# A change to a kernel

A Trainium2 kernel in raw Bass. Each change is traced through the code before it is run; then its result is given, and at the end why.

## The inputs

From the reference program:

~~~python
kernel_name = 'mk_adaln_d1_jaxref_r4_5ee368'
~~~

The reference program's inputs, by name, type and shape:

~~~text
L0_attn_x: float32 [4, 512, 512]
L0_attn_wq: float32 [512, 3072]
L0_attn_wkv_a: float32 [512, 192]
L0_attn_wkv_b: float32 [128, 4096]
L0_attn_wo: float32 [2048, 512]
L0_ffn_wa: float32 [512, 16]
L0_ffn_rg: float32 [16, 512, 256]
L0_ffn_rgb: float32 [16, 256]
L0_ffn_rw1: float32 [16, 512, 256]
L0_ffn_rb1: float32 [16, 256]
L0_ffn_rw2: float32 [16, 256, 512]
L0_ffn_rb2: float32 [16, 512]
L0_ffn_sg: float32 [2, 512, 256]
L0_ffn_sgb: float32 [2, 256]
L0_ffn_sw1: float32 [2, 512, 256]
L0_ffn_sb1: float32 [2, 256]
L0_ffn_sw2: float32 [2, 256, 512]
L0_ffn_sb2: float32 [2, 512]
L0_c: float32 [4, 512]
L0_wmod: float32 [512, 3072]
~~~

## The kernel

This version passes the check below. Parts that the changes do not touch are left out, as marked.

~~~python
from contextlib import ExitStack
import numpy as np
import concourse.bass as bass
from concourse import mybir
ALU = mybir.AluOpType
ACT = mybir.ActivationFunctionType
AX = mybir.AxisListType
F32 = mybir.dt.float32
F32R = mybir.dt.float32r
BF16 = mybir.dt.bfloat16
I32 = mybir.dt.int32
U32 = mybir.dt.uint32
B, S, D = 4, 512, 512
H, NOPE, ROPE, VD, LORA = 16, 128, 64, 128, 128
E, SH, F = 16, 2, 256
P = 128
DC = D // P
# ... lines 18 to 24 left out
HALF = ROPE // 2
# ... lines 26 to 31 left out
    def __init__(self, eng, sem, base=0):
        self.eng, self.sem, self.base, self.n = eng, sem, base, 0
# ... lines 34 to 39 left out
class Kernel:
    def __init__(self, nc, ctx, ins, out):
# ... lines 42 to 51 left out
        self.qpe_d = d("qpe_d", [B, H * HALF // P, P, P // HALF, S], F32)
# ... lines 53 to 60 left out
        self.ident = self.sb("ident", [P, P], F32)
    def sb(self, name, shape, dt, ctx=None):
        return (ctx or self.ctx).enter_context(self.nc.sbuf_tensor(name, shape, dt))
    def ps(self, name, shape, dt, ctx):
        return ctx.enter_context(self.nc.psum_tensor(name, shape, dt))
    def sem(self, name):
        self.sems.append(self.nc.alloc_semaphore(name=name))
        return self.sems[-1]
# ... lines 69 to 73 left out
def split3(nc, out, pairs):
    last = None
    for n, (sh, sl, mh, ml) in enumerate(pairs):
# ... lines 77 to 80 left out
class Front:
    def __init__(self, K, ctx):
# ... lines 83 to 90 left out
        self.csT = sb("f_csT", [P, DC, B], F32)
        self.x_in, self.t_in = [K.sem("p_x_in0"), K.sem("p_x_in1")], K.sem("p_t_in")
        self.pch, self.dch, self.step_v = K.sem("p_pch"), K.sem("p_dch"), K.sem("p_step_v")
        self.var_ok, self.rstd_ok, self.x_n = K.sem("p_var_ok"), K.sem("p_rstd_ok"), K.sem("p_x_n")
# ... lines 95 to 107 left out
    def norm(self, nc, dve, b, x):
        dve.wait_ge(self.rstd_ok, b + 1)
        for t in range(TB):
            m = nc.vector.tensor_scalar(x[:, t], x[:, t], self.mv[:, t, 0:1], self.rs[:, t:t + 1], ALU.subtract, ALU.mult)
        m.then_inc(self.x_n, 1)
# ... lines 113 to 115 left out
class Batch:
# ... lines 117 to 129 left out
        self.K = K
# ... lines 131 to 133 left out
    def load_q(self, sp, g, u):
        sp.dma_start(self.qpe[:, u].bitcast(F32), self.K.qpe_d.rearrange("b g (h r) k n -> (b g h) (r k) n", r=HALF)[bass.ds(g, 1)]
                     .rearrange("a p n -> p (a n)")).then_inc(self.q_in[u], 16)
    def raw(self, sp, b, e, q, shared):
        g_, w_, d_ = ("sg", "sw1", "sw2") if shared else ("rg", "rw1", "rw2")
        one = bass.ds(e, 1)
        row = slice(q * P, (q + 1) * P)
        f_, o = slice(q // 2 * P, (q // 2 + 1) * P), q % 2 * (D // 2)
        ins = self.K.ins
        for n, src in enumerate((ins["L0_ffn_" + g_][one, row, :], ins["L0_ffn_" + w_][one, row, :],
# ... lines 144 to 151 left out
    def latents_stored(self, eng):
        eng.wait_ge(self.out_k, 16 * (P // HALF + 1) * B)
        eng.wait_ge(self.out_c, 16 * B)
class Weights:
    def __init__(self, K, ctx):
        sb = lambda n, s, d: K.sb(n, s, d, ctx)
        self.spare = sb("w_spare", [P, DC, 2, S], F32)
        self.hl = sb("w_hl", [P, 2, 2, D], F32R)
        self.ml = sb("w_ml", [P, 2, 2, D], F32R)
        self.wq = sb("w_wq", [P, 2, DC, P], F32)
        self.wo = sb("w_wo", [P, 2, D], F32)
        self.wkv = sb("w_wkv", [P, 2, KVD], F32)
        self.wqT = sb("w_wqT", [P, D], F32)
        self.kvT = sb("w_kvT", [P, KVD], F32)
        self.wm = sb("w_wm", [P, 2, DC, D], F32)
        self.mrow = sb("w_mrow", [B, 2, D], F32)
        self.msgn = sb("w_msgn", [B, D], F32)
def stage_front(K, N, X, A, W, modcol):
    nc = K.nc
    NQ = H * ROPE
    NC = LORA + ROPE
    GH = P // HALF
    NG = H // GH
    KST = 16 * (GH + 1)
    FEW = B - 1
    assert NG == TB == DC == 4 and ROPE + ROPE == P and 1 + FEW * (NG + 1) == H
    batch = lambda f: (f + 1) % B
    head_l = lambda b: 1 + b * (NG + 1)
    head_g = lambda b, g: head_l(b) + 1 + g
    MODS = {(0, 1): 2, (0, 3): 3}
    CHUNKS = {0: [0], 1: [1], 2: [2, 3], 3: []}
    with ExitStack() as ctx:
        sb = lambda n, s, d: K.sb(n, s, d, ctx)
        wpe = sb("p_wpe", [P, DC, 2, NG, 2, P], F32R)
        wc = sb("p_wc", [P, DC, 2, 2 * P], F32R)
        mc = sb("p_mc", [P, 2, 2, DC], F32)
        hT = [sb("p_hT", [P, DC, 2, S], F32R), A.hT[:, 0]]
        ck_ = sb("p_ck", [P, 2, 2, S], F32R)
        cr_ = sb("p_cr", [P, TB, 2, P], F32R)
        qs = sb("p_qs", [P, 2, 4, S], F32R)
        xs = [X.x0, N.x]
        hf = N.acc[:, 0:2]
        cf = N.acc[:, 2]
        kr = N.acc[:, 3]
        qc = N.t[:, :, :].rearrange("p (a b) n -> p a b n", a=2)
        qr = N.h[:, :, :].rearrange("p (a b) n -> p a b n", a=2)
        tab = N.rows
        cs, csg = N.t[0:B, 0], N.t[0:B, 1]
        maskf = N.acc[:, 3, 0:P]
        ck = lambda b, n: A.cT[:, 0] if b == FEW and n == 0 else ck_[:, n]
        cr = lambda b: cr_ if b < FEW else A.cv
        wcst = N.h[:, :, :].rearrange("p a n -> p (a n)")[:, 0:DC * NC].rearrange("p (c n) -> p c n", c=DC)
        wst = qs[:, :, :, :].bitcast(F32).rearrange("p a b n -> p (a b n)").rearrange("p (c n) -> p c n", c=DC)
        px = K.ps("p_px", [P, 2, S], F32, ctx)
        pc = K.ps("p_pc", [P, 2, S], F32, ctx)
# ... lines 207 to 213 stand in the diff
        k_rd, k_rot, k_hi, k_lo = K.sem("p_k_rd"), K.sem("p_k_rot"), K.sem("p_k_hi"), K.sem("p_k_lo")
        qp, q_rd, rot, q_hi, q_lo = K.sem("p_qp"), K.sem("p_q_rd"), K.sem("p_rot"), K.sem("p_q_hi"), K.sem("p_q_lo")
        ct, r_hi, r_lo = K.sem("p_ct"), K.sem("p_r_hi"), K.sem("p_r_lo")
        out_h, out_q, out_k, out_c = A.out_h, A.out_q, A.out_k, A.out_c
# ... lines 218 to 224 stand in the diff
        in_s, out_s = [K.sem("w_in0"), K.sem("w_in1")], A.out_s
        tr, ev, mm, s_hi, s_lo = K.sem("w_tr"), K.sem("w_ev"), K.sem("w_mm"), K.sem("w_hi"), K.sem("w_lo")
        def store_q(sp, b, g):
            sp.wait_ge(q_lo, b * NG + g + 1)
            sp.dma_start(K.qpe_d[batch(b), g].rearrange("p k n -> p (k n)"),
                         qs[:, g % 2].rearrange("p k n -> p (k n)").bitcast(F32)).then_inc(out_q[g % 2], 16)
        def sync(sp, late):
            def load_x(b):
                sp.dma_start(xs[b % 2][:, :, :], K.ins["L0_attn_x"][batch(b)].rearrange("(t p) n -> p t n", p=P)).then_inc(X.x_in[b % 2], 16)
            def load(h):
                u = h % 2
                sp.dma_start(W.wq[:, u], K.ins["L0_attn_wq"].rearrange("(c p) n -> p c n", p=P)[
                    :, :, h * QD:h * QD + NOPE]).then_inc(in_s[u], 16)
                sp.dma_start(W.wkv[:, u], K.ins["L0_attn_wkv_b"][:, h * KVD:(h + 1) * KVD]).then_inc(in_s[u], 16)
                sp.dma_start(W.wo[:, u], K.ins["L0_attn_wo"][h * VD:(h + 1) * VD, :]).then_inc(in_s[u], 16)
            def load_mod(v):
                sp.dma_start(W.wm[:, v % 2], K.ins["L0_wmod"].rearrange("(c p) (v n) -> v p c n", p=P, n=D)[v]
                             ).then_inc(wm_in[v % 2], 16)
            def head(h):
                u = h % 2
                if h + 2 < H:
                    sp.wait_ge(mm, h + 1)
                    load(h + 2)
                sp.wait_ge(s_lo, 2 * h + 2)
                sp.dma_start(K.wqk_d[h:h + 1].rearrange("a p s c n -> p (a s) (c n)"),
                             W.hl[:, u].bitcast(F32)).then_inc(out_s[u], 16)
                sp.dma_start(K.mhl_d[h // 2, :, u], W.ml[:, u].bitcast(F32)).then_inc(out_s[u], 16)
            def store_h(b):
                sp.wait_ge(h_hi, b * DC + DC)
                sp.wait_ge(h_lo, b * DC + DC)
                sp.dma_start(K.hT_d[batch(b)].rearrange("p c s n -> p (c s n)"),
                             hT[b % 2].rearrange("p c s n -> p (c s n)").bitcast(F32)).then_inc(out_h[b % 2], 16)
            def store_k(b):
                sp.wait_ge(c_lo, b + 1)
                sp.dma_start(K.cT_d[batch(b)].rearrange("p s n -> p (s n)"),
                             ck_[:, 0].rearrange("p s n -> p (s n)").bitcast(F32)).then_inc(out_k, 16)
                sp.wait_ge(k_lo, b + 1)
                for k in range(GH):
                    sp.dma_start(K.kpe_d[batch(b), k::GH].rearrange("p s n -> p (s n)"),
                                 ck_[k * HALF:(k + 1) * HALF, 1].rearrange("p s n -> p (s n)").bitcast(F32)).then_inc(out_k, 16)
            def store_c(b):
                sp.wait_ge(r_lo, b + 2)
                sp.dma_start(K.c_d[batch(b)].rearrange("p t s n -> p (t s n)"),
                             cr_[:, :, :, :].rearrange("p t s n -> p (t s n)").bitcast(F32)).then_inc(out_c, 16)
            def store_mod(v):
                sp.wait_ge(mod_ok, v - 1)
# ... lines 271 to 280 stand in the diff
                sp.dma_start(wst[:, c].rearrange("p (h q) -> p h q", q=ROPE), wqv[:, c, :, NOPE:QD]).then_inc(w_in, 16)
            sp.dma_start(maskf, K.ins["c_const"][1]).then_inc(mask_in, 16)
            load_x(1)
            load(1)
            sp.dma_start(N.rows[:, :, :], K.ins["c_rope"].rearrange("a p n -> p a n")).then_inc(t_in, 16)
            sp.wait_ge(row_mm, 2)
            load_mod(2)
            load_mod(3)
            head(0)
            for b in range(FEW):
                if b + 2 < B:
                    sp.wait_ge(x_t, b * DC + DC)
                    load_x(b + 2)
                store_h(b)
                if b:
                    store_q(sp, b - 1, NG - 1)
                head(head_l(b))
                for g in range(NG):
                    if g:
                        store_q(sp, b, g - 1)
                    if g == 1:
                        store_k(b)
                    elif g == 2:
                        store_c(b)
                    head(head_g(b, g))
                    if (b, g) in MODS:
                        store_mod(MODS[b, g])
            b = FEW
            store_q(sp, b - 1, NG - 1)
            for u in range(2):
                sp.wait_ge(out_s[u], 32 * (H // 2))
                sp.wait_ge(mod_out[u], 16 * (len(MODS) // 2))
            for i in range(2):
                A.load_w(sp, i, i)
                A.raw(sp, i, 0, i, False)
            sp.wait_ge(k_lo, b + 1)
            sp.wait_ge(out_h[0], 16 * (B // 2 + 1))
            A.latents_stored(sp)
            late()
            for k in range(GH):
                sp.dma_start(A.kpe[k::GH, 0].rearrange("p s n -> p (s n)").bitcast(F32),
                             ck_[k * HALF:(k + 1) * HALF, 1].rearrange("p s n -> p (s n)").bitcast(F32)).then_inc(k_in, 16)
            store_q(sp, b, 0)
            sp.wait_ge(out_q[0], 16 * (b * NG // 2 + 2))
            for i in range(2):
                A.load_q(sp, i, i)
            for g in range(1, NG - 1):
                store_q(sp, b, g)
        def last_rows(sp):
            store_q(sp, FEW, NG - 1)
        def gpsimd(pool):
            def add(b, g):
                pool.wait_ge(q_rd, b * NG + g + 3)
                nc.gpsimd.tensor_tensor(qr[:, g % 2, 0], qc[:, 0, 0], qc[:, 1, 1], ALU.subtract)
                nc.gpsimd.tensor_tensor(qr[:, g % 2, 1], qc[:, 0, 1], qc[:, 1, 0], ALU.add).then_inc(rot, 1)
            def q_low(b, g):
                pool.wait_ge(q_hi, b * NG + g + 1)
                nc.gpsimd.tensor_tensor(qs[:, g % 2, 1::2], qr[:, g % 2], qs[:, g % 2, 0::2].bitcast(F32),
                                        ALU.subtract).then_inc(q_lo, 1)
# ... lines 340 to 345 stand in the diff
            X.rstd(nc, pool, 1)
            for b in range(B):
                for g in range(NG):
                    add(b, g)
                    if g == NG - 1 and b + 2 < B:
                        X.rstd(nc, pool, b + 2)
                    q_low(b, g)
            pool.wait_ge(q_lo, B * NG)
        def scalar(act):
            def h_high(b, c):
                v = b % 2
                act.wait_ge(x_t, b * DC + c + 1)
                if c == 0:
                    act.wait_ge(mc_ok, b + 1)
                act.wait_ge(out_h[v], b // 2 * 16 + 16)
                nc.scalar.activation(hT[v][:, c, 0], px[:, c % 2], ACT.Identity, bias=mc[:, v, 0, c:c + 1],
                                     scale=mc[:, v, 1, c:c + 1]).then_inc(h_hi, 1)
            def q_high(b, g):
                act.wait_ge(rot, b * NG + g + 2)
                act.wait_ge(out_q[g % 2], (b * 2 + g // 2) * 16 + 16)
                nc.scalar.activation(qs[:, g % 2, 0::2], qr[:, g % 2], ACT.Copy).then_inc(q_hi, 1)
            def take(h):
                act.wait_ge(tr, h + 1)
                nc.scalar.activation(W.wqT[:, :], pw, ACT.Copy).then_inc(ev, 1)
                nc.scalar.activation(W.kvT[:, :], pm[:, 0:KVD], ACT.Copy).then_inc(ev, 1)
            def high(h):
                u = h % 2
                act.wait_ge(mm, h + 1)
                if h >= 2:
                    act.wait_ge(out_s[u], h // 2 * 32)
                nc.scalar.activation(W.hl[:, u, 0], pw, ACT.Copy).then_inc(s_hi, 1)
                nc.scalar.activation(W.ml[:, u, 0], pm, ACT.Copy).then_inc(s_hi, 1)
            def latents(b):
                act.wait_ge(cp, b * 2 + 1)
                nc.scalar.activation(cf, pc[:, 0], ACT.Copy)
                act.wait_ge(out_k, b * KST + KST)
                nc.scalar.activation(ck(b, 0)[:, 0], pc[:, 0], ACT.Copy).then_inc(c_hi, 1)
            def rope_key(b):
                act.wait_ge(k_rot, b + 1)
                nc.scalar.activation(ck(b, 1)[:, 0], kr, ACT.Copy).then_inc(k_hi, 1)
            def turned(b):
                act.wait_ge(ct, b + 1)
                if b < FEW:
                    act.wait_ge(out_c, b * 16 + 16)
                nc.scalar.activation(cr(b)[:, :, 0], pc[:, 0].rearrange("p (t n) -> p t n", t=TB), ACT.Copy).then_inc(r_hi, 1)
            for u in range(2):
                act.sem_inc(out_h[u], 16)
                act.sem_inc(out_q[u], 16)
            act.sem_inc(out_k, KST)
            act.sem_inc(out_c, 16)
            act.wait_ge(c_in, 16)
            nc.scalar.activation(csg, cs, ACT.Sigmoid).then_inc(silu, 1)
            act.wait_ge(wc_in, 16)
            nc.scalar.activation(wc[:, :, 0, 0:P], wcst[:, :, 0:LORA], ACT.Copy).then_inc(w_hi, 1)
            for e in range(2):
                part = wcst[:, :, LORA + e:NC:2]
                for i in range(2):
                    o = P + (e * 2 + i) * HALF
                    nc.scalar.activation(wc[:, :, 0, o:o + HALF], part, ACT.Copy).then_inc(w_hi, 1)
# ... lines 405 to 411 left out
            for c in range(DC):
                for e in range(2):
                    nc.scalar.activation(wpe[:, c, 0, :, e].rearrange("p g (h r) -> p g h r", r=HALF),
                                         wst[:, c, e::2].rearrange("p (g h r) -> p g h r", h=GH, r=HALF),
                                         ACT.Copy).then_inc(w_hi, 1)
# ... lines 417 to 440 left out
        def vector(dve):
            ch = Chain(dve, dch)
            def columns(b):
                nc.vector.tensor_copy(mc[:, b % 2], modcol[:, batch(b)]).then_inc(mc_ok, 1)
            def stats(b):
                X.stats(nc, dve, b, xs[b % 2], (b % 2, b // 2 * 16 + 16))
            def norm(b):
                X.norm(nc, dve, b, xs[b % 2])
                columns(b)
            def h_whole_low(b, c):
                v = b % 2
                dve.wait_ge(h_hi, b * DC + c + 1)
                nc.vector.tensor_scalar(hf[:, c % 2], px[:, c % 2], mc[:, v, 1, c:c + 1], mc[:, v, 0, c:c + 1],
                                        ALU.mult, ALU.add).then_inc(h_full, 1)
                dve.wait_ge(h_full, b * DC + c + 1)
                nc.vector.tensor_tensor(hT[v][:, c, 1], hf[:, c % 2], hT[v][:, c, 0].bitcast(F32), ALU.subtract).then_inc(h_lo, 1)
            def low(h):
                u = h % 2
                dve.wait_ge(s_hi, 2 * h + 1)
                nc.vector.tensor_tensor(W.hl[:, u, 1], pw, W.hl[:, u, 0].bitcast(F32), ALU.subtract).then_inc(s_lo, 1)
                dve.wait_ge(s_hi, 2 * h + 2)
                nc.vector.tensor_tensor(W.ml[:, u, 1], pm, W.ml[:, u, 0].bitcast(F32), ALU.subtract).then_inc(s_lo, 1)
            def mod_row(v):
                m = W.mrow[:, v % 2]
                dve.wait_ge(mod_mm, v - 1)
                nc.vector.tensor_copy(m, pr).then_inc(mod_ev, 1)
                dve.wait_ge(mod_ev, v - 1)
                if v == 2:
                    ch.after(nc.vector.tensor_scalar(W.msgn[:, :], m, 0.0, 2.0, ALU.is_ge, ALU.mult))
                    ch.after(nc.vector.tensor_scalar(W.msgn[:, :], W.msgn[:, :], -1.0, None, ALU.add))
                    ch.after(nc.vector.tensor_tensor(m, m, W.msgn[:, :], ALU.mult))
                    ch.after(nc.vector.tensor_scalar(m, m, 0.25, None, ALU.max))
                    ch.after(nc.vector.tensor_tensor(m, m, W.msgn[:, :], ALU.mult))
                dve.sem_inc(mod_ok, 1)
            def latents(b):
                dve.wait_ge(c_hi, b + 1)
                nc.vector.tensor_tensor(ck(b, 0)[:, 1], pc[:, 0], ck(b, 0)[:, 0].bitcast(F32), ALU.subtract).then_inc(c_lo, 1)
            def rope_key(b):
                dve.wait_ge(cp, b * 2 + 2)
                dve.wait_ge(rot, b * NG + 1)
                nc.vector.tensor_tensor(qc[:, 0, 0], pc[:, 1], tab[:, 2], ALU.mult)
                nc.vector.tensor_tensor(qc[ROPE:P, 1, 0], pc[0:ROPE, 1], tab[0:ROPE, 3], ALU.mult)
                nc.vector.tensor_tensor(qc[0:ROPE, 1, 0], pc[ROPE:P, 1], tab[ROPE:P, 3], ALU.mult).then_inc(k_rd, 1)
                dve.wait_ge(k_rd, b + 2)
                nc.vector.tensor_tensor(kr, qc[:, 0, 0], qc[:, 1, 0], ALU.add).then_inc(k_rot, 1)
            def rope_key_low(b):
                dve.wait_ge(k_hi, b + 1)
                nc.vector.tensor_tensor(ck(b, 1)[:, 1], kr, ck(b, 1)[:, 0].bitcast(F32), ALU.subtract).then_inc(k_lo, 1)
            def turned(b):
                dve.wait_ge(r_hi, b + 1)
                nc.vector.tensor_tensor(cr(b)[:, :, 1], pc[:, 0].rearrange("p (t n) -> p t n", t=TB),
                                        cr(b)[:, :, 0].bitcast(F32), ALU.subtract).then_inc(r_lo, 1)
            def rotate(b, g):
                dve.wait_ge(qp, b * NG + g + 1)
                dve.wait_ge(rot, b * NG + g + 1)
                src = pq[:, g % 2 if b == FEW else 0]
                for k in range(2):
                    m = nc.vector.tensor_tensor(qc[:, k], src, tab[:, k:k + 1].broadcast_to([P, 2, S]), ALU.mult)
                m.then_inc(q_rd, 1)
            dve.sem_inc(q_rd, 2)
            for credit in (r_lo, k_rd, rot):
                dve.sem_inc(credit, 1)
            dve.wait_ge(silu, 1)
            nc.vector.tensor_tensor(csg, csg, cs, ALU.mult).then_inc(silu, 1)
            dve.wait_ge(cs_t, 1)
# ... lines 506 to 526 stand in the diff
                h_whole_low(0, c)
            low(0)
            for c in range(DC):
                for e in range(2):
                    dve.wait_ge(w_hi, 5 + c * 2 + e + 1)
                    v_ = lambda s: wpe[:, c, s, :, e].rearrange("p g (h r) -> p g h r", r=HALF)
                    nc.vector.tensor_tensor(v_(1), wst[:, c, e::2].rearrange("p (g h r) -> p g h r", h=GH, r=HALF),
                                            v_(0).bitcast(F32), ALU.subtract).then_inc(w_lo, 1)
            stats(1)
            dve.wait_ge(t_in, 16)
            for b in range(B):
                latents(b)
                if b < FEW:
                    norm(b + 1)
                    low(head_l(b))
                rope_key(b)
                for g in range(NG):
                    if g == 0:
                        dve.wait_ge(k_rot, b + 1)
                    rotate(b, g)
                    if g == 0:
                        rope_key_low(b)
                    if b < FEW:
                        low(head_g(b, g))
                        for c in CHUNKS[g]:
                            h_whole_low(b + 1, c)
                    if g == 1:
                        turned(b)
                    if (b, g) in MODS:
                        mod_row(MODS[b, g])
                    if g == NG - 1 and b + 2 < B:
                        stats(b + 2)
            dve.wait_ge(k_in, 16 * GH)
        def tensor(pe):
            def x_trans(b, c):
                if b or c >= 2:
                    pe.wait_ge(h_full, b * DC + c - 1)
                for t in range(TB):
                    m = nc.tensor.transpose(px[:, c % 2, t * P:(t + 1) * P], xs[b % 2][:, t, c * P:(c + 1) * P], K.ident[:, :])
                m.then_inc(x_t, 1)
            def product(out, b, w):
                h = hT[b % 2]
                return split3(nc, out, [(w(c, 0), w(c, 1), h[:, c, 0], h[:, c, 1]) for c in range(DC)])
            def latent(b, n):
# ... lines 571 to 577 stand in the diff
                for t in range(TB):
                    m = nc.tensor.transpose(pc[:, 0, t * P:(t + 1) * P], cf[:, t * P:(t + 1) * P], K.ident[:, :])
                m.then_inc(ct, 1)
            def transposes(h):
                u = h % 2
                pe.wait_ge(in_s[u], h // 2 * 48 + 48)
                if h:
                    pe.wait_ge(s_lo, 2 * h)
                for c in range(DC):
                    nc.tensor.transpose(pw[:, c * P:(c + 1) * P], W.wq[:, u, c], K.ident[:, :])
                for n in range(2):
                    t = nc.tensor.transpose(pm[:, n * P:(n + 1) * P], W.wkv[:, u, n * P:(n + 1) * P], K.ident[:, :])
                t.then_inc(tr, 1)
            def products(h):
                pe.wait_ge(ev, 2 * h + 2)
                for c in range(DC):
                    nc.tensor.matmul(pw[:, c * P:(c + 1) * P], W.wqT[:, c * P:(c + 1) * P], W.kvT[:, 0:P], start=True, stop=True)
                nc.tensor.matmul(pm, W.kvT[:, P:2 * P], W.wo[:, h % 2], start=True, stop=True).then_inc(mm, 1)
            def mod(b, v):
                pe.wait_ge(k_rd, b + 2)
                if v > 2:
                    pe.wait_ge(mod_ev, v - 2)
                pe.wait_ge(wm_in[v % 2], v // 2 * 16 + 16)
                for c in range(DC):
                    m = nc.tensor.matmul(pr, X.csT[:, c], W.wm[:, v % 2, c], start=c == 0, stop=c == DC - 1)
                m.then_inc(mod_mm, 1)
            def queries(b, g, e):
                s = g % 2 if b == FEW else 0
                return product(pq[:, s, e], b, lambda c, w: wpe[:, c, w, g, e])
            pe.wait_ge(const_in, 16)
            pe.wait_ge(silu, 2)
            for c in range(DC):
# ... lines 610 to 630 stand in the diff
            products(0)
            pe.wait_ge(col_ok, 1)
            for b in range(FEW):
                pe.wait_ge(h_lo, b * DC + DC)
                latent(b, 0)
                transposes(head_l(b))
                if b:
                    pe.wait_ge(mod_ev, min(2 * b, len(MODS)))
                latent(b, 1)
# ... lines 640 to 646 stand in the diff
                    queries(b, g, 1).then_inc(qp, 1)
                    products(head_g(b, g))
                    if (b, g) in MODS:
                        mod(b, MODS[b, g])
                    pe.wait_ge(x_n, b + 2)
                    for c in CHUNKS[g]:
                        x_trans(b + 1, c)
                    if g == 1:
                        turned(b)
            b = FEW
            pe.wait_ge(h_lo, b * DC + DC)
            latent(b, 0)
            latent(b, 1)
            pe.wait_ge(s_lo, 2 * H)
            for g in range(NG):
                if g != 1:
                    pe.wait_ge(q_rd, b * NG + g + (2 if g == 0 else 1))
                queries(b, g, 0)
                queries(b, g, 1).then_inc(qp, 1)
                if g == 1:
                    turned(b)
    return (sync, gpsimd, scalar, vector, tensor, last_query, last_rows), (q_rd, 2 + B * NG), mask_z
class SecondNorm:
    def __init__(self, K, ctx):
        self.K = K
        sb = lambda n, s, d: K.sb(n, s, d, ctx)
        self.acc = sb("n_acc", [P, TB, D], F32)
        self.x = sb("n_x", [P, TB, D], F32)
        self.t = sb("n_t", [P, TB, D], F32)
        self.h = sb("n_h", [P, TB, D], F32)
        self.rows = sb("n_rows", [P, 4, D], F32)
        self.b2 = sb("n_b2", [P, D], F32)
        self.st = sb("n_st", [P, TB, 6], F32)
        self.mv = sb("n_mv", [P, TB, 2], F32)
        self.ve = sb("n_ve", [P, TB], F32)
        self.rs = sb("n_rs", [P, TB], F32)
        self.half = sb("n_half", [P, TB], F32)
    def sems(self, pre):
        s = lambda n: self.K.sem(pre + n)
        self.loaded, self.pch, self.dch, self.step = s("n_loaded"), s("n_pch"), s("n_dch"), s("n_step")
        self.acc_used, self.x1_ok, self.var_ok = s("n_acc_used"), s("n_x1_ok"), s("n_var_ok")
        self.h2_out, self.base_out = s("n_h2_out"), s("n_base_out")
        self.rstd_ok = s("n_rstd_ok")
    def prepare(self, pool):
        nc, ins = self.K.nc, self.K.ins["L0_ffn_sb2"]
        self.chain = Chain(pool, self.pch)
        self.cleared()
        self.chain.after(nc.gpsimd.memset(self.half[:, :], -0.5))
        for e in range(SH):
            pool.dma_start(self.t[:, e], ins[e:e + 1, :].broadcast_to([P, D])).then_inc(self.loaded, 16)
        pool.wait_ge(self.loaded, 16 * SH)
        self.chain.after(nc.gpsimd.tensor_tensor(self.b2[:, :], self.t[:, 0], self.t[:, 1], ALU.add))
    def cleared(self):
# ... lines 700 to 702 left out
        K = self.K
# ... lines 704 to 706 left out
    def steps(self, pool, b):
        K, nc, tt = self.K, self.K.nc, self.K.nc.gpsimd.tensor_tensor
# ... lines 709 to 720 left out
        row = lambda v: lambda i: self.rows[:, v:v + 1].broadcast_to([P, 1, D])
        tile_of = lambda src: lambda i: src[:, i:i + 1]
        tiles(t, self.acc, row(0), ALU.mult, ch.sem)
# ... lines 724 to 727 left out
        for i in range(TB):
            nc.gpsimd.tensor_scalar(self.h[:, i], self.x[:, i], self.mv[:, i, 0:1], self.rs[:, i:i + 1],
                                    ALU.subtract, ALU.mult).then_inc(ch.sem, 1)
            ch.n += 1
        pool.wait_ge(ch.sem, ch.base + ch.n)
        tiles(h, h, row(2), ALU.mult, ch.sem)
        tiles(h, h, row(1), ALU.add, ch.sem)
        pool.dma_start(K.h2_d[b * S:(b + 1) * S].rearrange("(t p) n -> p t n", p=P), h[:, :, :]).then_inc(self.h2_out, 16)
        tiles(t, h, lambda i: self.b2[:, :].unsqueeze(1).broadcast_to([P, 1, D]), ALU.add, ch.sem)
        tiles(t, t, row(3), ALU.mult, ch.sem)
# ... lines 738 to 759 left out
    def last_scaled(self, dve, h):
        dve.wait_ge(self.rstd_ok, 1)
        for i in range(TB):
            self.K.nc.vector.tensor_scalar(h[:, i], self.x[:, i], self.mv[:, i, 0:1], self.rs[:, i:i + 1],
                                           ALU.subtract, ALU.mult).then_inc(self.dch, 1)
# ... lines 765 to 788 left out
def stage_attention(K, N, X, A, front, rotated, mask_z):
# ... lines 790 to 796 left out
    with ExitStack() as ctx:
# ... lines 798 to 805 left out
        mrow = sb("a_mrow", [B, 2, D], F32)
        nmax, rsum, rinv = stat[:, 0], stat[:, 1], stat[:, 2]
        mh = sb("a_mh", [P, 2, 2, 2, D], F32R)
        wm = sb("a_wm", [P, 2, DC, D], F32)
        pT = sb("a_pT", [P, 2, 2, NPT], F32R)
        oT = sb("a_oT", [P, 2, 2, S], F32R)
        msgn = wm[0:B, 0, 0]
        acc = N.acc
        mask = X.mask
# ... lines 815 to 881 left out
        with nc.Block() as block:
            @block.sync
            def _(sp):
# ... lines 885 to 935 left out
                def load_wm():
                    for u in range(2):
                        sp.dma_start(wm[:, u], K.ins["L0_wmod"].rearrange("(c p) (v n) -> v p c n", p=P, n=D)[4 + u]
# ... lines 939 to 959 left out
            def _(pool):
# ... lines 961 to 971 left out
                def signs():
                    ch, m = Chain(pool, mod_ch), mrow[:, 1]
# ... lines 974 to 979 left out
                    pool.dma_start(K.mod_d[:, 4 * D:6 * D], mrow[:, :, :].rearrange("b v n -> b (v n)")).then_inc(mod_out, 16)
# ... lines 981 to 1017 left out
            def _(act):
# ... lines 1019 to 1033 left out
                def p_high(g, u):
                    for k, (src, dst, _) in enumerate(groups):
# ... lines 1036 to 1073 left out
            def _(dve):
# ... lines 1075 to 1092 left out
                def mod_row(u):
                    dve.wait_ge(mod_mm, u + 1)
                    if u:
                        nc.vector.tensor_copy(mrow[:, u], spare_bank[u]).then_inc(mod_ev, 1)
                    else:
                        nc.vector.tensor_scalar(mrow[:, u], spare_bank[u], 1.0, None, ALU.add).then_inc(mod_ev, 1)
                def q_low(g):
                    dve.wait_ge(q_hi, g + 1)
                    nc.vector.scalar_tensor_tensor(out=qT[:, 1], in0=psX[:, :], scalar=SCALE, in1=qT[:, 0].bitcast(F32),
                                                   op0=ALU.mult, op1=ALU.subtract).then_inc(q_lo, 1)
                def o_low(n, half, bank=psY[:, :]):
                    cols = HALF_[half][0]
                    dve.wait_ge(o_hi, n * 2 + half + 1)
                    nc.vector.tensor_tensor(oT[:, :, 1, cols], two_of(bank), oT[:, :, 0, cols].bitcast(F32),
                                            ALU.subtract).then_inc(o_lo, 1)
                def p_low(g, u):
                    for k, (src, dst, _) in enumerate(groups):
                        dve.wait_ge(p_hi, g * 3 + k + 1)
                        nc.vector.tensor_tensor(pT[:, u, 1, dst], src, pT[:, u, 0, dst].bitcast(F32), ALU.subtract).then_inc(p_lo, 1)
                def split_low(b, i):
                    dve.wait_ge(sp_hi, i + 1)
                    nc.vector.tensor_tensor(ws[:, b, 1], rw[:, b], ws[:, b, 0].bitcast(F32), ALU.subtract).then_inc(sp_lo, 1)
# ... lines 1115 to 1154 left out
                for i, (n, t) in enumerate(rest):
# ... lines 1156 to 1162 left out
            def _(pe):
# ... lines 1164 to 1184 left out
                def values(n, half, bank=psY[:, :], ahead=0):
# ... lines 1186 to 1192 left out
                    for m, (j, i, k, cs, ps) in enumerate(parts):
# ... lines 1194 to 1197 left out
                def mod(u, cs):
                    pe.wait_ge(wm_in[u], 16)
                    for c in cs:
                        m = nc.tensor.matmul(spare_bank[u], X.csT[:, c], wm[:, u, c], start=c == 0, stop=c == DC - 1)
                    if c == DC - 1:
                        m.then_inc(mod_mm, 1)
                def transposes(g):
                    pe.wait_ge(nr, g * 4 + 4)
                    for k, (dst, _, parts) in enumerate(groups):
                        for j, o in parts:
                            for i in range(j, TB):
                                m = nc.tensor.transpose(dst[:, o + (i - j) * P:o + (i - j + 1) * P],
                                                        pr[i][:, j * P:(j + 1) * P], K.ident[:, :])
# ... lines 1211 to 1250 left out
                for i, (n, t) in enumerate(rest):
# ... lines 1252 to 1255 left out
def stage_ffn(K, N, w1):
# ... lines 1257 to 1267 left out
    with ExitStack() as ctx:
# ... lines 1269 to 1298 left out
        row = sb("s_row", [P, 2], F32)
# ... lines 1300 to 1330 left out
        before = small[:, E:E + E * E].rearrange("p (e f) -> p e f", f=E)
# ... lines 1332 to 1343 left out
        py = pl[:, 0:FC * PB]
        pgf = pg[:, :, :, :].rearrange("p a b n -> p (a b) n")
        final = {LAST: [po[:, 0], po[:, 1], px[:, :], pl[:, :]], 2: [pg[:, 0, 0], pg[:, 0, 1], pg[:, 1, 0], pg[:, 1, 1]]}
        sem = lambda n: K.sem("s_" + n)
# ... lines 1348 to 1387 left out
        with nc.Block() as block:
            @block.sync
            def _(sp):
# ... lines 1391 to 1413 left out
                sp.dma_start(row[:, 0:1], K.ins["c_row"]).then_inc(c_in, 16)
# ... lines 1415 to 1425 left out
                for p in (0, 32):
                    for n, (name, o) in enumerate((("rgb", 0), ("rb1", F))):
# ... lines 1428 to 1487 left out
                for i, t in enumerate(turns):
# ... lines 1489 to 1493 left out
            def _(pool):
# ... lines 1495 to 1525 left out
                for i, t in enumerate(turns):
# ... lines 1527 to 1638 left out
            def _(dve):
# ... lines 1640 to 1643 left out
                def h_low(b, c):
                    dve.wait_ge(h_hi, turn(c, b) + 1)
                    tt_(hT[:, b, c, 1], spot(c, b), hT[:, b, c, 0].bitcast(F32), ALU.subtract).then_inc(h_lo, 1)
# ... lines 1647 to 1652 left out
                def y_low(b, m):
                    dve.wait_ge(y_hi, place_of[b] * NU + m + 1)
                    tt_(yT[:, m, 1], ys[:, m % 2], yT[:, m, 0].bitcast(F32), ALU.subtract).then_inc(y_lo, 1)
# ... lines 1656 to 1664 left out
                def constants_():
                    dve.wait_ge(c_in, 48)
                    ch.after(v.tensor_copy(tri[:, :], trif))
                    ch.after(v.tensor_scalar(ids, blk[:, 0:NT], float(P), row[:, 0:1], ALU.mult, ALU.add))
                def best(m, hot):
                    if hot is oh1:
                        dve.wait_ge(sig, 1)
                    ch.after(v.tensor_reduce(m[:, :], af, AX.X, ALU.max))
                    ch.after(tt_(t1, af, over(m[:, :]), ALU.is_equal))
                    ch.after(tt_(t1, t1, under(rev), ALU.mult))
                    ch.after(v.tensor_reduce(mt[:, :], t1, AX.X, ALU.max))
# ... lines 1676 to 1682 left out
                def ranked():
                    dve.wait_ge(ranks, 2)
                    for k, hot in enumerate((oh1, oh2)):
                        ch.after(tt_(t1, pr.rearrange("p (t e) -> p t e", e=E), hot, ALU.mult))
                        ch.after(v.tensor_reduce(rk[:, k], t1, AX.X, ALU.add))
# ... lines 1688 to 1692 left out
                def counts():
# ... lines 1694 to 1697 left out
                    ch.after(v.tensor_reduce(first[:, :], tt, AX.X, ALU.add))
                def blocks_of():
                    ch.after(tt_(prod, hots, first[:, :].unsqueeze(1).broadcast_to([P, TOP * NT, E]), ALU.mult))
                    ch.after(v.tensor_reduce(own, prod, AX.X, ALU.add))
# ... lines 1702 to 1713 left out
                def tables():
# ... lines 1715 to 1718 left out
                    ch.after(v.tensor_reduce(bef[:, 0], cmp, AX.X, ALU.add))
                    ch.after(v.tensor_reduce(bef[:, 1], cmp[:, :, RS - 1::RS], AX.X, ALU.add))
# ... lines 1721 to 1724 left out
                    ch.after(v.tensor_scalar(row[:, 1:2], row[:, 0:1], -32.0, None, ALU.add))
                    ch.after(v.memset(sel[64:P], 0.0))
                    ch.after(v.tensor_scalar(sel[0:32], bef[0:32, 0], row[0:32, 0:1], None, ALU.is_equal))
                    ch.after(v.tensor_scalar(sel[32:64], bef[32:64, 0], row[32:64, 1:2], None, ALU.is_equal))
# ... lines 1729 to 1737 left out
                tt_(two[:, :], K.ident[0:2 * E, 0:E], K.ident[0:2 * E, E:2 * E], ALU.add)
# ... lines 1739 to 1741 left out
                tt_(wa[:, :, E:2 * E], waf[:, :, :], wa[:, :, 0:E].bitcast(F32), ALU.subtract).then_inc(wa_ok, 1)
# ... lines 1743 to 1795 left out
                def x_low(k, u):
                    dve.wait_ge(x_hi, k + 1)
                    tt_(xT[:, u % 2, 1], px[:, :].rearrange("p (c n) -> p c n", c=DC), xT[:, u % 2, 0].bitcast(F32),
                        ALU.subtract).then_inc(x_lo, 1)
# ... lines 1800 to 1804 left out
                for t in range(TB - 1):
                    if t == 1:
                        dve.wait_ge(bs_hi, 1)
                        tt_(bs[32:32 + E].rearrange("p a n -> p (a n)"), braw[32:32 + E].rearrange("p a n -> p (a n)"),
                            eT[32:32 + E].rearrange("p u s f n -> p (u s f n)").bitcast(F32), ALU.subtract).then_inc(bs_ok, 1)
# ... lines 1810 to 1812 left out
                def step(j, u):
# ... lines 1814 to 1823 left out
                    tt_(eT[:, u % 2, 1], py.rearrange("p (f n) -> p f n", f=FC), eT[:, u % 2, 0].bitcast(F32),
                        ALU.subtract).then_inc(e_lo, 1)
# ... lines 1826 to 1837 left out
                def combine(its):
# ... lines 1839 to 1844 left out
                    for k, i in enumerate(its):
                        dve.wait_ge(cch, n + k + 1)
                        tt_(at[:, i % NA], at[:, i % NA], gb4[:, turns[i] // TB], ALU.mult).then_inc(cch, 1)
                    for k, i in enumerate(its):
# ... lines 1849 to 1900 left out
            def _(pe):
                def x_trans(b, c):
                    n = turn(c, b)
                    if n >= 6:
                        pe.wait_ge(h_lo, n if b == LAST and c else n - 1)
                    src = N.h if b in (0, LAST) else hx[:, b % 2]
                    for t in range(TB):
                        m = nc.tensor.transpose(spot(c, b)[:, t * P:(t + 1) * P], src[:, t, c * P:(c + 1) * P], K.ident[:, :])
                    m.then_inc(x_t, 1)
# ... lines 1910 to 1947 left out
                def part(b, t, ms, dst=None):
# ... lines 1949 to 1955 left out
                def first_two(b, between=None):
                    pe.wait_ge(y_lo, b * NU + NU - 1)
                    for t in range(2):
# ... lines 1959 to 1964 left out
                        part(b, t, range(NU - 1))
# ... lines 1966 to 1968 left out
                    for t in range(2):
                        part(b, t, [NU - 1]).then_inc(sh_o, 1)
                def closing(b):
# ... lines 1972 to 1975 left out
                    for t in range(2):
# ... lines 1977 to 1980 left out
                        part(b, t, range(NU - 1), final[b][t])
                    pe.wait_ge(y_lo, n + NU)
                    for t in range(2):
                        part(b, t, [NU - 1], final[b][t]).then_inc(sh_o, 1)
                    if b == 2:
                        pe.wait_ge(y_ok, n + NU)
                    for t in range(2, TB):
                        part(b, t, range(NU), final[b][t]).then_inc(sh_o, 1)
# ... lines 1989 to 2001 left out
                for c in range(DC):
                    x_trans(0, c)
                for m in range(2):
                    first_(0, m, 0, gate)
                    if m == 0:
                        pe.wait_ge(wa_in, 48)
                        for f in range(FC):
                            t = nc.tensor.transpose(po[:, 0, f * 2 * SH:(f + 1) * 2 * SH], bst[:, f * P:(f + 1) * P],
                                                    K.ident[0:2 * SH, 0:2 * SH])
                        t.then_inc(bias_t, 1)
                    pe.wait_ge(hx_in[1 - m], 16)
                    x_trans(1 + m, 0)
                    x_trans(1 + m, 1)
                    first_(0, m, 1, up)
                    x_trans(1 + m, 2)
                    x_trans(1 + m, 3)
# ... lines 2018 to 2023 left out
                x_trans(LAST, 0)
                by_token(0)
                router(1)
                x_trans(LAST, 1)
# ... lines 2028 to 2030 left out
                x_trans(LAST, 2)
                first_(0, 3, 1, up)
                x_trans(LAST, 3)
# ... lines 2034 to 2061 left out
                def trans(k, j, u):
# ... lines 2063 to 2065 left out
                    for c in range(DC):
                        m = nc.tensor.transpose(px[:, c * P:(c + 1) * P], xg[:, u % XS, c * P:(c + 1) * P], K.ident[:, :])
# ... lines 2068 to 2097 left out
                def step(k, e, s, old):
# ... lines 2099 to 2108 left out
                    else:
                        part(1, 3, (3,)).then_inc(sh_o, 1)
                    pe.wait_ge(em, k + 1)
                    for f in range(FC):
                        m = nc.tensor.transpose(py[:, f * PB:(f + 1) * PB], y2[:, u % 2, f * P:(f + 1) * P], K.ident[:, :])
# ... lines 2114 to 2118 left out
                part(1, 3, (0,))
                pe.wait_ge(tab_ok, 1)
                trans(0, 0, 0)
                part(1, 3, (1, 2))
# ... lines 2123 to 2142 left out
def program(nc, ins, out):
    with ExitStack() as ctx:
        K = Kernel(nc, ctx, ins, out)
        K_N = ExitStack()
        with K_N:
            N = SecondNorm(K, K_N)
            with ExitStack() as own:
                W = Weights(K, own)
            hT = K.sb("a_hT", [P, 2, DC, 2, S], F32R, K_N)
            K.rows_in, K.shared_in = nc.alloc_semaphore(name="x_rows_in"), nc.alloc_semaphore(name="x_shared_in")
            modcol = N.b2[:, 0:B * 2 * DC].rearrange("p (b v c) -> p b v c", b=B, v=2)
            with ExitStack() as att:
                A = Batch(K, att, hT)
                X = Front(K, att)
                stage_attention(K, N, X, A, *stage_front(K, N, X, A, W, modcol))
# ... lines 2158 to 2162 left out
def constants():
    inv = (np.float32(1.0) / np.float32(10000.0) ** (np.arange(HALF, dtype=np.float32) * np.float32(2.0)
                                                     / np.float32(ROPE))).astype(np.float32)
    ang = (np.arange(S, dtype=np.float32)[:, None] * inv[None, :]).astype(np.float32)
    cos, sin = np.tile(np.cos(ang).T, (P // HALF, 1)), np.tile(np.sin(ang).T, (P // HALF, 1))
# ... lines 2168 to 2173 left out
    row = np.arange(P, dtype=np.float32)[:, None]
    return {"c_rope": rope, "c_const": const, "c_small": small, "c_row": row}
# ... lines 2176 to 2188 left out
~~~

## The check

Each version is built for the chip and then run in the instruction-level simulator with its race detector on. The run must end, and the outputs must be finite and agree with the reference within bounds. A version can fail by a data race, a semaphore race, a deadlock, NaN or inf, wrong values, a read of memory that it has not written, or a refusal by the build. The simulator fills memory that was never written with NaN and refuses most reads of bytes that still belong to an earlier tile.

## Change 1, to the kernel above

~~~diff
--- before.py
+++ after.py
@@ -207,7 +207,9 @@
         pq = K.ps("p_pq", [P, 2, 2, S], F32, ctx)
         pw, pm = pq[:, 1, 0], pq[:, 1, 1]
         pr = pc[0:B, 1]
+        pcol = lambda v: pc[:, v, 0:DC * B]
         w_in, wc_in, t_in, w_hi, w_lo = (K.sem("p_w_in"), K.sem("p_wc_in"), X.t_in, K.sem("p_w_hi"), K.sem("p_w_lo"))
+        wc_lo = K.sem("p_wc_lo")
         x_n, x_t, mc_ok = X.x_n, K.sem("p_x_t"), K.sem("p_mc_ok")
         h_hi, h_full, h_lo = K.sem("p_h_hi"), K.sem("p_h_full"), K.sem("p_h_lo")
         cp, c_hi, c_lo = K.sem("p_cp"), K.sem("p_c_hi"), K.sem("p_c_lo")
@@ -218,7 +220,7 @@
         const_in, c_in, silu, cs_t, cs_ok = (K.sem("w_const_in"), K.sem("w_c_in"), K.sem("w_silu"), K.sem("w_cs_t"),
                                              K.sem("w_cs_ok"))
         wm_in = [K.sem("w_wm_in0"), K.sem("w_wm_in1")]
-        row_mm, row_ok, col_t, col_ok = K.sem("w_row_mm"), K.sem("w_row_ok"), K.sem("w_col_t"), K.sem("w_col_ok")
+        row_mm, col_ok = K.sem("w_row_mm"), K.sem("w_col_ok")
         mask_in, mask_z, k_in = K.sem("w_mask_in"), K.sem("w_mask_z"), K.sem("p_k_in")
         mod_mm, mod_ev, mod_ok, dch = K.sem("w_mod_mm"), K.sem("w_mod_ev"), K.sem("w_mod_ok"), K.sem("w_dch")
         mod_out = [K.sem("w_mod_out0"), K.sem("w_mod_out1")]
@@ -271,10 +273,10 @@
                 sp.dma_start(K.mod_d[:, v * D:(v + 1) * D], W.mrow[:, v % 2]).then_inc(mod_out[v % 2], 16)
             sp.dma_start(K.ident[:, :], K.ins["c_const"][0]).then_inc(const_in, 16)
             sp.dma_start(cs, K.ins["L0_c"]).then_inc(c_in, 16)
+            load_mod(0)
             load_x(0)
-            load_mod(0)
+            load_mod(1)
             sp.dma_start(wcst[:, :, :], K.ins["L0_attn_wkv_a"].rearrange("(c p) n -> p c n", p=P)).then_inc(wc_in, 16)
-            load_mod(1)
             load(0)
             wqv = K.ins["L0_attn_wq"].rearrange("(c p) (h q) -> p c h q", p=P, q=QD)
             for c in range(DC):
@@ -340,6 +342,14 @@
             nc.gpsimd.memset(X.half[:, :], -0.5).then_inc(X.pch, 1)
             pool.wait_ge(X.pch, 1)
             X.rstd(nc, pool, 0)
+            pool.wait_ge(w_hi, 5)
+            nc.gpsimd.tensor_tensor(wc[:, :, 1, 0:P], wcst[:, :, 0:LORA], wc[:, :, 0, 0:P].bitcast(F32), ALU.subtract).then_inc(wc_lo, 1)
+            for e in range(2):
+                part = wcst[:, :, LORA + e:NC:2]
+                for i in range(2):
+                    o = P + (e * 2 + i) * HALF
+                    nc.gpsimd.tensor_tensor(wc[:, :, 1, o:o + HALF], part, wc[:, :, 0, o:o + HALF].bitcast(F32),
+                                            ALU.subtract).then_inc(wc_lo, 1)
             nc.gpsimd.memset(X.mask[:, 0:S - P], 0.0).then_inc(mask_z, 1)
             pool.wait_ge(mask_in, 16)
             nc.gpsimd.tensor_copy(X.mask[:, S - P:S], maskf).then_inc(mask_z, 1)
@@ -506,21 +516,10 @@
             nc.vector.tensor_copy(X.csT[:, :, :], pw[:, 0:DC * B].rearrange("p (c b) -> p c b", b=B)).then_inc(cs_ok, 1)
             stats(0)
             X.norm(nc, dve, 0, xs[0])
-            dve.wait_ge(row_mm, 1)
-            nc.vector.tensor_copy(W.mrow[:, 0], pw[0:B]).then_inc(row_ok, 1)
-            dve.wait_ge(w_hi, 5)
-            nc.vector.tensor_tensor(wc[:, :, 1, 0:P], wcst[:, :, 0:LORA], wc[:, :, 0, 0:P].bitcast(F32), ALU.subtract).then_inc(w_lo, 1)
-            for e in range(2):
-                part = wcst[:, :, LORA + e:NC:2]
-                for i in range(2):
-                    o = P + (e * 2 + i) * HALF
-                    nc.vector.tensor_tensor(wc[:, :, 1, o:o + HALF], part, wc[:, :, 0, o:o + HALF].bitcast(F32),
-                                            ALU.subtract).then_inc(w_lo, 1)
             dve.wait_ge(row_mm, 2)
-            nc.vector.tensor_scalar(W.mrow[:, 1], pm[0:B], 1.0, None, ALU.add).then_inc(row_ok, 1)
-            dve.wait_ge(col_t, 1)
-            nc.vector.tensor_copy(modcol[:, :, :, :], pc[:, 0, 0:2 * DC * B].rearrange(
-                "p (v c b) -> p b v c", v=2, c=DC)).then_inc(col_ok, 1)
+            nc.vector.tensor_copy(modcol[:, :, 0, :], pcol(0).rearrange("p (c b) -> p b c", b=B))
+            nc.vector.tensor_scalar(modcol[:, :, 1, :], pcol(1).rearrange("p (c b) -> p b c", b=B),
+                                    1.0, None, ALU.add).then_inc(col_ok, 1)
             dve.wait_ge(col_ok, 1)
             columns(0)
             for c in range(DC):
@@ -571,7 +570,7 @@
                 if n == 0:
                     pe.wait_ge(r_lo, b + 1)
                     pe.wait_ge(k_rd, b + 1)
-                    pe.wait_ge(w_lo, 5)
+                    pe.wait_ge(wc_lo, 5)
                 product(pc[:, n], b, lambda c, s: wc[:, c, s, n * P:(n + 1) * P]).then_inc(cp, 1)
             def turned(b):
                 pe.wait_ge(c_lo, b + 1)
@@ -610,21 +609,16 @@
                 t = nc.tensor.transpose(pw[:, c * B:(c + 1) * B], csg[:, c * P:(c + 1) * P], K.ident[0:B, 0:B])
             t.then_inc(cs_t, 1)
             pe.wait_ge(cs_ok, 1)
-            for v, row in enumerate((pw, pm)):
+            for v in range(2):
                 pe.wait_ge(wm_in[v], 16)
-                for c in range(DC):
-                    m = nc.tensor.matmul(row[0:B], X.csT[:, c], W.wm[:, v, c], start=c == 0, stop=c == DC - 1)
-                m.then_inc(row_mm, 1)
-                if v == 0:
-                    pe.wait_ge(x_n, 1)
-                    x_trans(0, 0)
-                    x_trans(0, 1)
-            pe.wait_ge(row_ok, 2)
-            for v in range(2):
-                for c in range(DC):
-                    o = (v * DC + c) * B
-                    t = nc.tensor.transpose(pc[:, 0, o:o + B], W.mrow[:, v, c * P:(c + 1) * P], K.ident[0:B, 0:B])
-            t.then_inc(col_t, 1)
+                for m in range(DC):
+                    for c in range(DC):
+                        r = nc.tensor.matmul(pcol(v)[:, m * B:(m + 1) * B], W.wm[:, v, c, m * P:(m + 1) * P], X.csT[:, c],
+                                             start=c == 0, stop=c == DC - 1)
+                r.then_inc(row_mm, 1)
+            pe.wait_ge(x_n, 1)
+            x_trans(0, 0)
+            x_trans(0, 1)
             transposes(0)
             x_trans(0, 2)
             x_trans(0, 3)
@@ -640,7 +634,7 @@
                 products(head_l(b))
                 for g in range(NG):
                     if b + g == 0:
-                        pe.wait_ge(w_lo, 5 + 2 * DC)
+                        pe.wait_ge(w_lo, 2 * DC)
                     pe.wait_ge(q_rd, b * NG + g + 2)
                     queries(b, g, 0)
                     transposes(head_g(b, g))
~~~

### Trace

1. Hunks, in order.
 - Names: adds `pcol(v) = pc[:, v, 0:DC * B]` (16 fp32 columns in each of `pc`'s two banks) and semaphore `wc_lo`; drops `row_ok`, `col_t`.
 - sync: `load_mod(0)` moves ahead of `load_x(0)`, and `load_mod(1)` ahead of the `wcst` load.
 - gpsimd: five subtractions write `wc[:, :, 1, ...]` and raise `wc_lo`, between `X.rstd(nc, pool, 0)` and the mask memset.
 - vector: those five leave; the row copies into `W.mrow` and the `col_t` read leave; two instructions read `pcol(0)`, `pcol(1)` into `modcol`.
 - tensor `latent`: waits `wc_lo` 5 instead of `w_lo` 5.
 - tensor start: row products and turning transposes become 32 column matmuls; `x_trans(0, 0)` and `(0, 1)` follow both groups.
 - tensor loop: `w_lo` threshold goes from 13 to 8.

2. Shapes of the new matmul. The stationary operand `W.wm[:, v, c, m * P:(m + 1) * P]` is [128, 128]; the moving `X.csT[:, c]` is [128, 4]; the output `pcol(v)[:, m * B:(m + 1) * B]` is [128, 4]. The product is `lhsT.T @ rhs`, so partition p, column m*4+b holds mod[b, m*128+p] for variant v. At m=0 columns 0..3 are used, at m=3 columns 12..15. Both operands are fp32 in SBUF and the output is fp32 in PSUM, inside one bank. Legal.

3. Does `start` in one group spoil another in the same bank? For v=0 the order is m=0 with c=0..3, then m=1 with c=0..3, up to m=3. The Trainium skill's PSUM page says a first matmul clears written bits over the bank and written quadrants, but not data. Group m=0 has already taken its four terms when m=1 clears bits, and nothing accumulates into m=0 again. The columns are disjoint, so the 16 sums survive. The groups are sequential, not interleaved.

4. Reading the columns. `pcol(0).rearrange("p (c b) -> p b c", b=B)` takes column c*4+b to [b, c], shape [128, 4, 4]. `modcol[:, :, 0, :]` from "p (b v c)" is also [128, 4, 4]. Variant 1 gets `1.0` with `ALU.add`, which the old code applied to row 1 before turning. The order of the old view "(v c b) -> p b v c" agrees. Values are unchanged apart from rounding order.

5. Ordering of `pc`. VectorE waits `row_mm` 2. `r.then_inc(row_mm, 1)` sits on the last matmul (m=3, c=3) of each v, and matmuls complete in program order, so both banks are finished at 2. The next PE writer of `pc` is `latent(0, 0)`, after `pe.wait_ge(col_ok, 1)`. `col_ok` sits only on the second VectorE instruction; does it cover the first, which reads bank 0? The skill gives VectorE's queue as strict FIFO, so the copy ends before the add signals. `columns(0)` reads `modcol` after VectorE's own wait on `col_ok` 1, which covers the same-engine read after write. Between `row_mm` 2 and `col_ok` PE writes only `px`, `pw` and `pm`, in other banks. No collision.

6. Ordering of `pw`. The transposes of `csg` fill `pw` columns 0..15; VectorE copies them to `X.csT` and raises `cs_ok`. PE waits `cs_ok` 1 before the matmuls, so the later `transposes(0)`, which writes `pw` and `pm`, has that read behind it. The removed `row_ok` wait protected row reads of `pw`/`pm`, and those reads are gone as well.

7. `W.wm` reuse. `load_mod(2)` and `load_mod(3)` follow `sp.wait_ge(row_mm, 2)`, so all 32 reads of slots 0 and 1 are done. `wm_in[0]` reaches 16 from v=0 and 32 only after that wait; PE waited on 16 earlier, so no mixed increments. The reordered loads hold no waits. `W.mrow` is now first written in `mod_row(2)`, at slot 0, before that slot is stored.

8. GpSimd subtractions. `wcst` is SBUF (`N.h`), `wc` is SBUF F32R: no PSUM operand, and `q_low` also has GpSimd write an F32R tile by subtraction. First piece: [128, 4, 128]. For e=0, i=0: o=128 and `part` is 128:192:2, 32 columns; for e=1, i=1: o=224, ending at 256. All of `wc`'s 256 low columns are written, under the indices the products read.
 Their inputs: `pool.wait_ge(w_hi, 5)` covers ScalarE's five high writes, which follow `wc_in` 16, so the raw loads have landed too.

9. Can a write to `N.h` overtake these reads, now that they sit on another engine? `qr` is `N.h`, first written by GpSimd in `add(0, 0)` after `q_rd` 3. The two initial credits make 2; the third comes from `rotate(0, 0)`, which needs `qp` 1, hence PE past `latent(0, 0)` and `wc_lo` 5. All five reads have completed by then. VectorE's `qc` is `N.t`, a different tile. Closed.

10. `wc` readers. `latent(0, 0)` waits `wc_lo` 5, raised once per completed subtraction; the GPSIMD page says completion needs all eight cores. That also implies `w_hi` 5. `latent(b, 1)` follows on the same queue.
 The count of `w_lo`: VectorE now raises it 4*2 = 8 times, all for `wpe`, and PE waits for 2*DC = 8. VectorE's own waits `5 + c * 2 + e + 1` on `w_hi` run 6 to 13 and still match ScalarE's counts. Whether an omitted line waits on `w_lo`, `row_ok` or `col_t` cannot be settled here.

11. Deadlock search. PE needs `wm_in` 16 twice, both unblocked DMAs, so `row_mm` reaches 2. VectorE goes through `stats(0)`, the norm (GpSimd `rstd` 0 precedes the new wait), then `row_mm` 2, then `col_ok` and `mc_ok`. PE passes `x_n` 1, runs x_trans 0 and 1, and x_trans(0, 2) wants `h_full` 1, which needs `h_hi` 1 from ScalarE: `x_t` 1, `mc_ok` 1 and the credited `out_h`. GpSimd waits `w_hi` 5, which ScalarE reaches after only `c_in` and `wc_in`. No cycle.

12. Does the later mask copy endanger `maskf`, which shares `N.acc[:, 3]` with `kr`? `kr` is first written in `rope_key(0)`, after `norm(1)`, which waits `rstd_ok` 2. That comes from `X.rstd(nc, pool, 1)`, still issued behind the mask copy on GpSimd. The added work only delays both. The first `ck_`/`cf` writes touch other slices.

13. Weighing. No fault was followed to a failure. The riskiest new access is GpSimd's read of `wcst` in `N.h` and write of `wc`, closed by `pool.wait_ge(w_hi, 5)` before and `pe.wait_ge(wc_lo, 5)` after. The column matmuls sharing a bank close on completed groups. The remaining doubt is omitted lines using a dropped name or the old `w_lo` count. The forecast is that the version passes.

Verdict before the run: it passes the check (chance of passing: 88 in 100).

### Result

The version passed the check. It also gave the right result on a Trainium2 chip.

## Why change 1 passed

A near version failed with a semaphore race:

~~~text
SemaphoreRace: DVE (I-2744) increments semaphore 128:p_w_lo from 5 to 6 and is not ordered after PE (I-5375)'s wait for it >= 5, which can be met by Pool (I-1021) (incremented it to 1), Pool (I-1022) (incremented it to 2), Pool (I-1023) (incremented it to 3), Pool (I-1024) (incremented it to 4), Pool (I-1025) (incremented it to 5) and also by Pool (I-1021) (incremented it to 1), Pool (I-1022) (incremented it to 2), Pool (I-1023) (incremented it to 3), Pool (I-1024) (incremented it to 4) and this update: on hardware the wait may pass after either.
~~~

From that version to this one:

~~~diff
--- before.py
+++ after.py
@@ -210,4 +210,5 @@
         pcol = lambda v: pc[:, v, 0:DC * B]
         w_in, wc_in, t_in, w_hi, w_lo = (K.sem("p_w_in"), K.sem("p_wc_in"), X.t_in, K.sem("p_w_hi"), K.sem("p_w_lo"))
+        wc_lo = K.sem("p_wc_lo")
         x_n, x_t, mc_ok = X.x_n, K.sem("p_x_t"), K.sem("p_mc_ok")
         h_hi, h_full, h_lo = K.sem("p_h_hi"), K.sem("p_h_full"), K.sem("p_h_lo")
@@ -343,5 +344,5 @@
             X.rstd(nc, pool, 0)
             pool.wait_ge(w_hi, 5)
-            nc.gpsimd.tensor_tensor(wc[:, :, 1, 0:P], wcst[:, :, 0:LORA], wc[:, :, 0, 0:P].bitcast(F32), ALU.subtract).then_inc(w_lo, 1)
+            nc.gpsimd.tensor_tensor(wc[:, :, 1, 0:P], wcst[:, :, 0:LORA], wc[:, :, 0, 0:P].bitcast(F32), ALU.subtract).then_inc(wc_lo, 1)
             for e in range(2):
                 part = wcst[:, :, LORA + e:NC:2]
@@ -349,5 +350,5 @@
                     o = P + (e * 2 + i) * HALF
                     nc.gpsimd.tensor_tensor(wc[:, :, 1, o:o + HALF], part, wc[:, :, 0, o:o + HALF].bitcast(F32),
-                                            ALU.subtract).then_inc(w_lo, 1)
+                                            ALU.subtract).then_inc(wc_lo, 1)
             nc.gpsimd.memset(X.mask[:, 0:S - P], 0.0).then_inc(mask_z, 1)
             pool.wait_ge(mask_in, 16)
@@ -570,5 +571,5 @@
                     pe.wait_ge(r_lo, b + 1)
                     pe.wait_ge(k_rd, b + 1)
-                    pe.wait_ge(w_lo, 5)
+                    pe.wait_ge(wc_lo, 5)
                 product(pc[:, n], b, lambda c, s: wc[:, c, s, n * P:(n + 1) * P]).then_inc(cp, 1)
             def turned(b):
@@ -634,5 +635,5 @@
                 for g in range(NG):
                     if b + g == 0:
-                        pe.wait_ge(w_lo, 5 + 2 * DC)
+                        pe.wait_ge(w_lo, 2 * DC)
                     pe.wait_ge(q_rd, b * NG + g + 2)
                     queries(b, g, 0)
~~~

The place most easily broken is the move of the five low-part subtractions of `wc` from VectorE to GpSimd, because VectorE still raises `w_lo` eight times for `wpe`. In the near version GpSimd's five pieces also raised `w_lo`, and PE waited `pe.wait_ge(w_lo, 5)` before the `wc` products. Nothing orders VectorE's first `wpe` increment after that wait: it needs `w_hi` 6 and VectorE's own earlier work, not GpSimd's fifth piece. The message says so: the wait for 5 can be met by Pool's five increments, or by four of them and the DVE update (I-2744). In the second case PE could read the last piece of `wc[:, :, 1, ...]` before it is written.

The passing version keeps it right with `wc_lo = K.sem("p_wc_lo")`: GpSimd alone raises it five times, and `pe.wait_ge(wc_lo, 5)` is met only by all five. `w_lo` is left to VectorE, with 2 * 4 = 8 increments and the wait `2 * DC` = 8. Before the change all 13 increments of `w_lo` came from VectorE in queue order, so 5 could mean only the `wc` pieces. The deciding rule, that a wait must not be satisfiable by different sets of increments, comes from the message.

The trace in hindsight. Step 10 decided it: `wc_lo` "raised once per completed subtraction", five in all, and `w_lo` raised 4*2 = 8 times by VectorE against a wait of 8. It did not spell out that a shared count would have been ambiguous, but its counts close that risk.



Step 10's doubt about omitted lines that use a dropped name or the old count is settled by the pass: the version built and ran. Step 11 rests partly on left-out bodies, such as `X.rstd` and `X.stats`; the run ended without a deadlock.

To carry over. When part of the work behind one semaphore moves to another engine, check whether an intermediate wait on that semaphore can now be met by the other engine's increments in place of the ones it was meant for.
